# A change to a kernel

A Trainium2 kernel in raw Bass for eight cores. Each change is traced through the code before it is run; then its result is given, and at the end why.

## The inputs

The reference program's inputs, by name, type and shape, before any split over the cores:

~~~text
L0_attn_a_x: float32 [8, 2048, 1024]
L0_attn_a_Wq: float32 [1024, 1024]
L0_attn_a_Wk: float32 [1024, 1024]
L0_attn_a_Wv: float32 [1024, 1024]
L0_attn_b_norm1_w: float32 [1024]
L0_attn_b_Wq: float32 [1024, 1024]
L0_attn_b_Wk: float32 [1024, 1024]
L0_attn_b_Wv: float32 [1024, 1024]
L0_attn_b_beta_w: float32 [1024, 1]
L0_attn_b_beta_b: float32 [1]
L0_attn_b_Wo: float32 [1024, 1024]
L0_attn_b_alpha_logit: float32 [1024]
L0_attn_b_norm2_w: float32 [1024]
L0_attn_b_w_gate: float32 [1024, 2048]
L0_attn_b_w_up: float32 [1024, 2048]
L0_attn_b_w_down: float32 [2048, 1024]
L0_ffn_w_router: float32 [1024]
L0_ffn_W1: float32 [1024, 4096]
L0_ffn_b1: float32 [4096]
L0_ffn_W2: float32 [4096, 1024]
L0_ffn_b2: float32 [1024]
~~~

## The kernel

This version passes the check below. Parts that the changes do not touch are left out, as marked.

~~~python
import numpy as np
import ml_dtypes
from contextlib import ExitStack
import concourse.bass as bass
import concourse.mybir as mybir
from concourse.bass_utils import run_bass_kernel_spmd
F32 = mybir.dt.float32
BF16 = mybir.dt.bfloat16
I32 = mybir.dt.int32
AF = mybir.ActivationFunctionType
ALU = mybir.AluOpType
AX = mybir.AxisListType.X
# ... lines 13 to 16 left out
D = 1024
# ... lines 18 to 21 left out
NT = T // P
# ... lines 23 to 51 left out
SIGNALS = [
    [('a_wv0', 16), ('ab_xrl0', 64), ('ab_m_dmm', 32)],
    [('a_wv1', 16), ('ab_xrl1', 64), ('ab_m_xadd', 64)],
# ... lines 55 to 58 left out
    [('a_wv2', 16)],
# ... lines 60 to 137 left out
    [('v0_scat1', 64), ('v1_scat1', 64)],
    [('v0_scat2', 64), ('v1_scat2', 64)],
    [('v0_scat3', 64), ('v1_scat3', 64)],
    [('v0_selld0', 16), ('v1_selld0', 16)],
    [('v0_selld1', 16), ('v1_selld1', 16)],
    [('v0_selld2', 16), ('v1_selld2', 16)],
    [('v0_selld3', 16), ('v1_selld3', 16)],
    [('v0_selt', 8), ('v1_selt', 8)],
    [('v0_selev', 8), ('v1_selev', 8)],
    [('v0_meta', 1), ('v1_meta', 1)],
    [('v0_h1mm', 64), ('v1_h1mm', 64)],
# ... lines 149 to 155 stand in the diff
    [('v0_upd0', 64)],
    [('v0_upd1', 64)],
    [('ab_xst0', 16)],
    [('ab_xst1', 16)],
    [('ab_xst2', 16)],
    [('ab_xst3', 16)],
    [('zrow', 16)],
    [('v0_ldw1', 64), ('v1_ldw1', 64)],
    [('v0_ldw2', 64), ('v1_ldw2', 64)],
    [('v0_ldr', 16), ('v1_ldr', 16)],
    [('v0_ldb2', 16), ('v1_ldb2', 16)],
# ... lines 167 to 169 left out
class Mem:
# ... lines 171 to 173 left out
    def sb(self, name, shape, dtype):
        return self.es.enter_context(self.nc.sbuf_tensor(name, list(shape), dtype))
    def ps(self, name, shape, dtype=F32):
        return self.es.enter_context(self.nc.psum_tensor(name, list(shape), dtype))
# ... lines 178 to 198 left out
def emit(b, consts, cD, wD, x_all, out, sel_dram, upd_dram, y_dram):
# ... lines 200 to 208 left out
    def sem(name):
        return handles[name]
    def at(name, count):
        return bases[name] + count
    def total(name):
        return totals[name]
# ... lines 215 to 217 left out
    x_tok = b.sb('x_tok', (P, NT * D), F32)
# ... lines 219 to 231 left out
    w_sel = b.sb('w_sel', (P, 8), F32)
# ... lines 233 to 244 left out
    bn12 = mv[:, 0:12 * NT]
# ... lines 246 to 258 left out
    r_bcs = [at_kib('r_bc', (P, D), F32, 120), at_kib('r_bc1', (P, D), F32, 130.25)]
    b2_bcs = [at_kib('b2_bc', (P, D), F32, 124), at_kib('b2_bc1', (P, D), F32, 84)]
    bwk = at_kib('bwk', (P, ND * D), BF16, 100)
    bwv = at_kib('bwv', (P, ND * D), BF16, 116)
    MOD_AT = [dict(xn=0, acc=0, sel_fm=34, w1=50, sel_tok=66, h1q=66, w2=84, sdg=100, cmp=108),
              dict(xn=34, acc=34, sel_fm=0, w1=98, sel_tok=66.25, h1q=66.25, w2=114, sdg=16, cmp=24)]
    MOD_SHAPE = dict(xn=((P, NT * SELW), BF16), acc=((P, 8 * D), F32), sel_fm=((P, ND * D), BF16), w1=((P, ND * D), BF16),
# ... lines 266 to 273 left out
    def center_router(v, r_bc):
        v.tensor_reduce(out=m_red[:, 0:1], in_=r_bc[:, :], axis=AX, op=ALU.add)
        v.drain()
        v.tensor_scalar(out=m_red[:, 0:1], in0=m_red[:, 0:1], scalar1=-1.0 / D, scalar2=None, op0=ALU.mult)
        v.drain()
        v.tensor_scalar(out=r_bc[:, :], in0=r_bc[:, :], scalar1=m_red[:, 0:1], scalar2=None, op0=ALU.add)
        v.drain()
    def router_dot_tile(v, inv, tt, i):
        v.scalar_tensor_tensor(out=dot_scrs[inv][i % 2], in0=x_tok[:, tt * D:(tt + 1) * D], scalar=1.0, in1=r_bcs[inv][:, :],
                               op0=ALU.mult, op1=ALU.mult, accum_out=m_dot[:, tt:tt + 1])
        if i % 2 == 1:
            v.drain()
    def emit_attn_a():
# ... lines 287 to 319 left out
        def z_of(tt):
            return x_tok[:, (NT - 2 + tt % 2) * D:(NT - 1 + tt % 2) * D]
        def diag_no(n):
            return n // B * NPE + n % B + 1
        def ymm_no(u):
            return u // 4 * 4 + u % 4 + 1
        def diag_of(n):
            return diag[:, n % B * P:(n % B + 1) * P]
        @blk.sync
        def attn_a_sync(s):
            s.dma_start(out=upd_dram.ap()[0:1, :], in_=cD['zrow']).then_inc(sem('zrow'), 16)
# ... lines 331 to 337 stand in the diff
                    s.wait_ge(sem('a_ymm'), at('a_ymm', ymm_no(old)))
                    if old % 4 == 3:
                        s.wait_ge(sem('a_z'), at('a_z', old // 4 + 1))
                    if old % 4 == 0:
                        s.wait_ge(sem('a_ownln'), at('a_ownln', old // 4 + 1))
                tt, bi = u // 4, 2 * (u % 4)
                k = u % NSLOT
                s.dma_start(out=ring[:, 2 * k * D:2 * (k + 1) * D].rearrange('p (q d) -> p q d', q=2),
                            in_=x_all[bi:bi + 2, tt * P:(tt + 1) * P, :].rearrange('b p d -> p b d')).then_inc(sem(f'a_ld{k}'), 16)
            s.wait_ge(sem('a_ymm'), at('a_ymm', ymm_no(4 * (NT - 2) + 1)))
            s.wait_ge(sem('a_ownln'), at('a_ownln', NT - 1))
# ... lines 349 to 352 left out
        def attn_a_gpsimd(g):
# ... lines 354 to 361 left out
            for gi in range(NGRP):
                g.wait_ge(sem('a_coef'), at('a_coef', gi + 1))
                for j in range(4):
# ... lines 365 to 369 left out
                    g.tensor_scalar(out=diag_of(n), in0=cS['ident32'][:, :], scalar1=coef[:, n:n + 1], scalar2=1.0,
                                    op0=ALU.mult, op1=ALU.mult).then_inc(sem('a_diag'), 1)
# ... lines 372 to 377 left out
            g.dma_start(out=r_bcs[0][:, :], in_=wD['f_router'][0, :].partition_broadcast(P)).then_inc(sem('v0_ldr'), 16)
            g.dma_start(out=b2_bcs[0][:, :], in_=wD['fb2'][0, :].partition_broadcast(P)).then_inc(sem('v0_ldb2'), 16)
            g.dma_start(out=fb1_s[:, :], in_=wD['fb1']).then_inc(sem('ld_fb1'), 16)
            for i in range(NT - 2):
# ... lines 382 to 386 left out
                g.dma_start(out=x_tok[:, tt * D:(tt + 1) * D], in_=x_all[0, tt * P:(tt + 1) * P, :],
                            accum_op=ALU.add).then_inc(sem(f'a_xadd{i % 4}'), 16)
# ... lines 389 to 394 left out
        def attn_a_scalar(s):
            def stats(gi):
                js = [j for j in range(4) if 4 * (gi % 2) + j not in DVE_STATS]
                s.drain()
                for q, j in enumerate(js):
# ... lines 400 to 402 left out
                    s.activation(out=scr_s[:, q * D:(q + 1) * D], in_=x_tile(n), func=AF.Identity, scale=1.0 / (32.0 * D),
                                 accum_out=mv[:, 2 * n:2 * n + 1])
                s.drain()
                for q, j in enumerate(js):
                    n = 4 * gi + j
                    ii = s.activation(out=scr_s[:, q * D:(q + 1) * D], in_=x_tile(n), func=AF.Square, scale=-1.0 / 32.0,
                                      bias=mv[:, 2 * n:2 * n + 1], accum_out=mv[:, 2 * n + 1:2 * n + 2])
                ii.then_inc(sem('a_stat'), 1)
            def own_norm(tt):
# ... lines 412 to 414 left out
                s.activation(out=onmr[:, tt:tt + 1], in_=nmean[:, tt:tt + 1], func=AF.Identity, scale=orst[:, tt:tt + 1])
# ... lines 416 to 418 left out
                s.activation(out=ownln[:, :], in_=x_tile(B * tt), func=AF.Identity, scale=orst[:, tt:tt + 1],
                             bias=onmr[:, tt:tt + 1]).then_inc(sem('a_ownln'), 1)
            def z_scale(tt):
# ... lines 422 to 425 left out
                s.activation(out=z_of(tt), in_=x_tile(n), func=AF.Identity, scale=coef[:, n:n + 1]).then_inc(sem('a_z'), 1)
            def q_evict(tt):
# ... lines 428 to 430 left out
                for h in range(2):
                    ii = s.activation(out=x_tok[:, tt * D + h * 512:tt * D + (h + 1) * 512],
                                      in_=qps[:, h * 512:(h + 1) * 512], func=AF.Identity)
                ii.then_inc(sem('a_qev'), 1)
            for k, dt in enumerate((2, 3, 6, 7)):
# ... lines 436 to 439 left out
                ii = s.activation(out=scr_s[:, k % 3 * D:(k % 3 + 1) * D], in_=wv32[:, dt * D:(dt + 1) * D], func=AF.Identity,
# ... lines 441 to 453 left out
            for i in range(NT - 1):
# ... lines 455 to 462 left out
                s.activation(out=scr_s[:, 0:D], in_=x_tok[:, tt * D:(tt + 1) * D], func=AF.Identity, scale=1.0 / (32.0 * D),
                             accum_out=ag2[:, 2 * tt:2 * tt + 1])
                s.drain()
                s.activation(out=scr_s[:, D:2 * D], in_=x_tok[:, tt * D:(tt + 1) * D], func=AF.Square, scale=-1.0 / 32.0,
                             bias=ag2[:, 2 * tt:2 * tt + 1], accum_out=ag2[:, 2 * tt + 1:2 * tt + 2]).then_inc(sem('a_tstat'), 1)
        @blk.tensor
        def attn_a_tensor(t):
            t.wait_ge(sem('ld_c'), at('ld_c', total('ld_c')))
# ... lines 471 to 547 left out
        def attn_a_vector(v):
            for dt in (0, 1, 4, 5):
                if dt % 2 == 0:
                    v.wait_ge(sem(f'a_wv{dt // 2}'), at(f'a_wv{dt // 2}', 16))
                ii = v.tensor_reduce(out=wvs_col[:, dt:dt + 1], in_=wv32[:, dt * D:(dt + 1) * D], axis=AX, op=ALU.add)
            ii.then_inc(sem('a_wvsum_v'), 1)
            def tiles(gi):
                for j in range(4):
# ... lines 556 to 561 left out
                    v.scalar_tensor_tensor(out=scr_v[:, j % 2 * D:(j % 2 + 1) * D], in0=x_tile(n), scalar=1.0, in1=wvs_bc[:, :],
                                           op0=ALU.mult, op1=ALU.mult, accum_out=dotw[:, n:n + 1])
                    if 4 * (gi % 2) + j in DVE_STATS:
                        v.bn_stats(sbn[:, 0:6], x_tile(n)[:, 0:512])
                        v.bn_stats(sbn[:, 6:12], x_tile(n)[:, 512:1024])
# ... lines 567 to 570 left out
            def coefs(gi):
                c0 = 4 * gi
                v.wait_ge(sem('a_stat'), at('a_stat', gi + 1))
                v.tensor_scalar(out=inv4[:, 0:4], in0=mv[:, 2 * c0 + 1:2 * c0 + 8:2], scalar1=1e-05, scalar2=None, op0=ALU.add)
                if gi % 2 == 0:
                    tt = gi // 2
                    v.tensor_scalar(out=nmean[:, tt:tt + 1], in0=mv[:, 2 * c0:2 * c0 + 1], scalar1=-1.0, scalar2=None, op0=ALU.mult)
# ... lines 578 to 580 left out
                v.tensor_tensor(out=coef[:, c0:c0 + 4], in0=dotw[:, c0:c0 + 4], in1=inv8[:, c0:c0 + 4],
                                op=ALU.mult).then_inc(sem('a_coef'), 1)
                v.drain()
            def mean_term(tt):
                c0 = B * tt
                v.tensor_tensor(out=aw8[:, 0:B], in0=coef[:, c0:c0 + B], in1=cS['mean_scale'][:, :], op=ALU.mult)
                v.drain()
                v.scalar_tensor_tensor(out=aw8[:, B:2 * B], in0=mv[:, 2 * c0:2 * c0 + 16:2], scalar=1.0, in1=aw8[:, 0:B],
                                       op0=ALU.mult, op1=ALU.mult, accum_out=nbias[:, tt:tt + 1])
# ... lines 590 to 594 left out
            def y_finish(tt):
# ... lines 596 to 600 left out
                for h in range(2):
                    ii = v.scalar_tensor_tensor(out=y16[:, h * 512:(h + 1) * 512], in0=yps[tt % 2][:, h * 512:(h + 1) * 512],
                                                scalar=nbias[:, tt:tt + 1], in1=z_of(tt)[:, h * 512:(h + 1) * 512], op0=ALU.add, op1=ALU.add)
# ... lines 604 to 609 left out
            v.wait_ge(sem('ld_c'), at('ld_c', total('ld_c')))
            v.drain()
            for dt in range(ND):
                ii = v.tensor_scalar(out=wvd[:, dt * P:(dt + 1) * P], in0=cS['ident32'][:, :], scalar1=wvs_col[:, dt:dt + 1],
                                     scalar2=None, op0=ALU.mult)
            ii.then_inc(sem('a_wvdiag'), 1)
            v.wait_ge(sem('a_wvmm'), at('a_wvmm', 1))
            v.tensor_reduce(out=wvs_mean, in_=qps[:, :], axis=AX, op=ALU.add)
            v.drain()
            v.tensor_scalar(out=wvs_mean, in0=wvs_mean, scalar1=-1.0 / D, scalar2=None, op0=ALU.mult)
            v.drain()
            v.tensor_scalar(out=wvs_bc[:, :], in0=qps[:, :], scalar1=wvs_mean, scalar2=None, op0=ALU.add)
# ... lines 622 to 636 left out
            def router_dot(i):
# ... lines 638 to 640 left out
                router_dot_tile(v, 0, tt, i)
            v.wait_ge(sem('v0_ldr'), at('v0_ldr', 16))
            center_router(v, r_bcs[0])
            for c in range(ND):
                sc = s_fm[:, (c % 2) * T:(c % 2 + 1) * T]
                v.wait_ge(sem('a_mmm'), at('a_mmm', c + 1))
                v.tensor_tensor_scan(out=sc[:, 1:T], data0=decay[:, 1:T], data1=mps[c % 2][:, 1:T], initial=0.0,
                                     op0=ALU.mult, op1=ALU.add).then_inc(sem('a_scan'), 1)
# ... lines 649 to 651 left out
                for side in range(2):
                    tt = c + side * (NT // 2)
                    v.tensor_tensor(out=x_tok[:, tt * D:(tt + 1) * D], in0=x_tok[:, tt * D:(tt + 1) * D],
                                    in1=sc[:, side::2], op=ALU.mult).then_inc(sem('a_prod'), 1)
# ... lines 656 to 660 left out
            for side in range(2):
                tt = ND - 1 + side * (NT // 2)
                v.tensor_tensor(out=x_tok[:, tt * D:(tt + 1) * D], in0=x_tok[:, tt * D:(tt + 1) * D],
                                in1=x_last[:, side * D:(side + 1) * D], op=ALU.add).then_inc(sem('a_xsum'), 1)
# ... lines 665 to 668 left out
            router_dot_tile(v, 0, ND - 1, NT - 2)
            router_dot_tile(v, 0, NT - 1, NT - 1)
            v.bn_aggr(ag2[:, 2 * NT - 2:2 * NT], bn12[:, 12 * (NT - 1):12 * NT])
            v.drain()
            v.tensor_scalar(out=ag2[:, 2 * NT - 2:2 * NT - 1], in0=ag2[:, 2 * NT - 2:2 * NT - 1], scalar1=1.0 / 32.0, scalar2=None, op0=ALU.mult)
    def bn_tile_hook(v, tt):
        v.drain()
        v.bn_stats(bn12[:, 12 * tt:12 * tt + 6], x_tok[:, tt * D:tt * D + 512])
        v.bn_stats(bn12[:, 12 * tt + 6:12 * tt + 12], x_tok[:, tt * D + 512:(tt + 1) * D])
# ... lines 678 to 698 left out
    def norm_stats(v, j):
        v.wait_ge(sem(f'ab_xin{j}'), at(f'ab_xin{j}', 32))
        for tt in (2 * j, 2 * j + 1):
            v.bn_stats(bn12[:, 12 * tt:12 * tt + 6], x_tok[:, tt * D:tt * D + 512])
            v.bn_stats(bn12[:, 12 * tt + 6:12 * tt + 12], x_tok[:, tt * D + 512:(tt + 1) * D])
    def norm_group_roots(v, g):
        v.drain()
        for tt in range(4 * g, 4 * g + 4):
            v.bn_aggr(ag2[:, 2 * tt:2 * tt + 2], bn12[:, 12 * tt:12 * tt + 12])
        v.drain()
        var4 = ag2[:, 8 * g + 1:8 * g + 8:2]
        v.tensor_scalar(out=ab_v8[:, 8 * g:8 * g + 4], in0=var4, scalar1=1e-05, scalar2=None, op0=ALU.add)
        v.tensor_scalar(out=ab_v8[:, 8 * g + 4:8 * g + 8], in0=var4, scalar1=1.0 + 1e-06, scalar2=1e-11, op0=ALU.mult, op1=ALU.add)
# ... lines 712 to 716 left out
    def norm_scales(v, g):
# ... lines 718 to 720 left out
        v.scalar_tensor_tensor(out=ab_nb[:, 4 * g:4 * g + 4], in0=mean4, scalar=-1.0, in1=ab_sq8[:, 8 * g:8 * g + 4],
                               op0=ALU.mult, op1=ALU.mult)
        v.tensor_copy(asc[:, 4 * g:4 * g + 4], ab_sq8[:, 8 * g + 4:8 * g + 8])
        v.scalar_tensor_tensor(out=bsc[:, 4 * g:4 * g + 4], in0=mean4, scalar=-1.0, in1=ab_sq8[:, 8 * g + 4:8 * g + 8],
                               op0=ALU.mult, op1=ALU.mult).then_inc(sem('ab_asc'), 1)
    def emit_mod(inv):
        V = f'v{inv}_'
        NQ4 = FF // D
        L = mod_buf[inv]
        xn, acc, sel_fm, sel_tok, h1q, w1, w2 = (L[k] for k in ('xn', 'acc', 'sel_fm', 'sel_tok', 'h1q', 'w1', 'w2'))
        sdg, cmp_ = L['sdg'], L['cmp']
        b2_bc = b2_bcs[inv]
# ... lines 733 to 748 left out
        h2ps = [es_ps.enter_context(nc.psum_tensor(V + f'h2ps{i}', [P, 512], F32)) for i in range(4)]
        es_ps.close()
        @blk.gpsimd
        def mod_gpsimd(g):
# ... lines 753 to 758 left out
            for q in range(1, NQ4):
# ... lines 760 to 772 left out
                if inv == 0 and q == 2:
                    g.wait_ge(sem(V + 'h2ev'), at(V + 'h2ev', 16))
                    g.dma_start(out=bwv[:, :].rearrange('p (k n) -> p k n', k=ND), in_=wD['bWv'].rearrange('(k p) n -> p k n', p=P)).then_inc(sem('ab_wv_ld'), 16)
            if inv == 0:
                g.wait_ge(sem('zrow'), at('zrow', 16))
                g.wait_ge(sem(V + 'gidx'), at(V + 'gidx', 4))
                for tt in range(NT):
                    if tt < 8:
                        g.wait_ge(sem(V + f'upd{tt % 2}'), at(V + f'upd{tt % 2}', 16 * (tt // 2 + 1)))
                        g.wait_ge(sem(V + 'xln'), at(V + 'xln', tt + 1))
                    if tt == 8:
                        g.wait_ge(sem(V + 'xln'), at(V + 'xln', NT))
                    g.indirect_dma_start(out=x_tok[:, tt * D:(tt + 1) * D], out_offset=None, in_=upd_dram.ap()[0:1 + P * min(tt + 1, 8), :],
                                         in_offset=bass.IndirectOffsetOnAxis(idx_add[:, tt:tt + 1], axis=0), bounds_check=bcz_reg,
                                         oob_is_err=True, compute_op=ALU.add).then_inc(sem(f'ab_xin{tt // 2}'), 16)
# ... lines 788 to 794 stand in the diff
                g.wait_ge(sem(V + 'sadd'), at(V + 'sadd', 128))
        @blk.sync
        def mod_sync(s):
            for j in range(4):
                s.wait_ge(sem(V + f'scat{j}'), at(V + f'scat{j}', 64))
            for j in range(4):
                s.dma_start(out=sel_tok.bitcast(F32)[:, j * SELW:(j + 1) * SELW].rearrange('p (c e) -> p c e', c=2),
# ... lines 802 to 808 stand in the diff
            else:
                dv = out.rearrange('(tt p) d -> p tt d', p=P)
                xv = x_tok[:, :].rearrange('p (tt d) -> p tt d', tt=NT)
                for j in range(4):
                    s.wait_ge(sem(V + 'xln'), at(V + 'xln', 4 * (j + 1)))
                    s.dma_start(out=dv[:, 4 * j:4 * j + 4, :], in_=xv[:, 4 * j:4 * j + 4, :]).then_inc(sem(V + 'xst'), 16)
        @blk.vector
        def mod_vector(v):
            if inv == 0:
                v.wait_ge(sem('a_tstat'), at('a_tstat', NT - 1))
            v.drain()
            v.tensor_scalar(out=m_rec[:, :], in0=ag2[:, 1::2], scalar1=1e-05, scalar2=None, op0=ALU.add)
# ... lines 821 to 824 left out
            v.tensor_tensor(out=m_score[:, :], in0=m_dot[:, :], in1=st['rstd'][:, :], op=ALU.mult).then_inc(sem(V + 'score'), 1)
            v.scalar_tensor_tensor(out=st['nmr'][:, :], in0=ag2[:, 0::2], scalar=mean_f, in1=st['rstd'][:, :], op0=ALU.mult, op1=ALU.mult)
            v.tensor_scalar(out=st['rstd1'][:, :], in0=st['rstd'][:, :], scalar1=1.0, scalar2=None, op0=ALU.add).then_inc(sem(V + 'nmr'), 1)
            v.drain()
            for g in range(4):
                v.tensor_tensor(out=sdg[:, g * 512:(g + 1) * 512].rearrange('p (q t) -> p q t', q=4),
                                in0=cS['ident32'][:, :].unsqueeze(1).to_broadcast([P, 4, P]),
                                in1=m_score[:, 4 * g:4 * g + 4].unsqueeze(2).to_broadcast([P, 4, P]), op=ALU.mult).then_inc(sem(V + 'sdiag'), 1)
            v.tensor_copy(meta_i, cS['tokid'][:, :])
            def rank_step(J):
# ... lines 835 to 839 left out
                ii = v.scalar_tensor_tensor(out=cmp_[:, c0:c0 + P], in0=bc[:, J * P:(J + 1) * P], scalar=m_score[:, J:J + 1],
                                            in1=cS['mask_jlt'][:, :], op0=ALU.is_le, op1=ALU.mult, accum_out=m_a2[:, J:J + 1])
                if n > 0:
                    ii = v.tensor_scalar(out=cmp_[:, c0 + P:c0 + P + n], in0=bc[:, (J + 1) * P:T], scalar1=m_score[:, J:J + 1],
                                         scalar2=None, op0=ALU.is_le, op1=ALU.add, accum_out=m_a1[:, J:J + 1])
                ii.then_inc(sem(V + 'cmp'), 1)
            def rank_finish(g):
# ... lines 847 to 849 left out
                v.tensor_tensor(out=m_nb[:, cols], in0=m_a1[:, cols], in1=m_a2[:, cols], op=ALU.add)
                for J in range(lo, hi):
                    v.tensor_reduce(out=m_red[:, J:J + 1], in_=rk[:, J:J + 16 * J + 1:16], axis=AX, op=ALU.add)
# ... lines 853 to 855 left out
                v.scalar_tensor_tensor(out=m_flag[:, cols], in0=m_red[:, cols], scalar=-(T // 2), in1=m_nb[:, cols], op0=ALU.add, op1=ALU.is_lt)
                v.drain()
                n = min(hi + 1, NT) - lo - 1
                v.tensor_tensor_scan(out=m_cum[:, lo + 1:lo + 1 + n], data0=cS['ones32'][:, 0:n], data1=m_flag[:, lo:lo + n],
                                     initial=m_cum[:, lo:lo + 1], op0=ALU.mult, op1=ALU.add).then_inc(sem(V + 'flag'), 1)
                v.scalar_tensor_tensor(out=m_nb[:, cols], in0=m_flag[:, cols], scalar=0.0, in1=cS['tokbig'][:, cols], op0=ALU.is_equal, op1=ALU.mult)
            def place(g):
# ... lines 863 to 865 left out
                v.tensor_tensor(out=idx_tok[:, cols], in0=pos[:, cols], in1=m_nb[:, cols], op=ALU.add).then_inc(sem(V + 'idx'), 1)
                if inv == 0:
                    v.scalar_tensor_tensor(out=idx_add[:, cols], in0=pos[:, cols], scalar=1.0, in1=m_flag[:, cols],
                                           op0=ALU.add, op1=ALU.mult).then_inc(sem(V + 'gidx'), 1)
# ... lines 870 to 881 left out
                v.wait_ge(sem(V + 'selt'), at(V + 'selt', c + 1))
                v.tensor_copy(sfm[:, :, c * P:(c + 1) * P], selps[c % 2][:, :].rearrange('p (dt r) -> p dt r', dt=ND)).then_inc(sem(V + 'selev'), 1)
            for j in range(4):
                v.wait_ge(sem(V + f'selld{j}'), at(V + f'selld{j}', 16))
            v.tensor_copy(idx_sel[:, :], sel_i)
            v.tensor_copy(w_sel[:, :], sel_w).then_inc(sem(V + 'meta'), 1)
            v.wait_ge(sem(V + 'ldb2'), at(V + 'ldb2', 16))
            for m in range(64):
                q, u = divmod(m, 16)
                rt, h = divmod(u, 2)
                v.wait_ge(sem(V + 'h2mm'), at(V + 'h2mm', m + 1))
# ... lines 893 to 900 stand in the diff
        def mod_scalar(s):
            s.wait_ge(sem(V + 'inv'), at(V + 'inv', 1))
            s.activation(out=st['rstd'][:, :], in_=m_rec[:, :], func=AF.Sqrt).then_inc(sem(V + 'rstd'), 1)
            s.wait_ge(sem(V + 'score'), at(V + 'score', 1))
            s.activation(out=meta_w, in_=m_score[:, :], func=AF.Sigmoid)
            s.wait_ge(sem(V + 'nmr'), at(V + 'nmr', 1))
            for tt in range(NT):
                s.activation(out=xn[:, tt * SELW:tt * SELW + D], in_=x_tok[:, tt * D:(tt + 1) * D], func=AF.Identity,
                             scale=st['rstd'][:, tt:tt + 1], bias=st['nmr'][:, tt:tt + 1]).then_inc(sem(V + 'xn'), 1)
            for tt in range(NT):
                s.activation(out=x_tok[:, tt * D:(tt + 1) * D], in_=x_tok[:, tt * D:(tt + 1) * D], func=AF.Identity,
                             scale=st['rstd1'][:, tt:tt + 1], bias=st['nmr'][:, tt:tt + 1]).then_inc(sem(V + 'xln'), 1)
            s.wait_ge(sem('ld_fb1'), at('ld_fb1', 16))
            s.wait_ge(sem(V + 'meta'), at(V + 'meta', 1))
            for n in range(64):
                q, u = divmod(n, 16)
                h, ft = divmod(u, 8)
# ... lines 918 to 927 stand in the diff
                t.wait_ge(sem('a_scan'), at('a_scan', ND))
            else:
                t.wait_ge(sem('ab_m_xadd'), at('ab_m_xadd', total('ab_m_xadd')))
            for g in range(4):
                t.wait_ge(sem(V + 'sdiag'), at(V + 'sdiag', g + 1))
                t.matmul(bc[:, g * 512:(g + 1) * 512], lhsT=cS['ones32'][:, :], rhs=sdg[:, g * 512:(g + 1) * 512],
                         start=True, stop=True).then_inc(sem(V + 'bc'), 1)
            def positions(g):
                t.wait_ge(sem(V + 'flag'), at(V + 'flag', g + 1))
                t.matmul(pos[:, 4 * g:4 * g + 4], lhsT=cS['mask_jlt'][:, :], rhs=m_flag[:, 4 * g:4 * g + 4], start=True, stop=False)
                t.matmul(pos[:, 4 * g:4 * g + 4], lhsT=cS['ones32'][:, :], rhs=m_cum[:, 4 * g:4 * g + 4],
# ... lines 939 to 957 left out
            for q in range(NQ4):
# ... lines 959 to 971 left out
                for u in range(16):
                    m = 16 * q + u
                    rt, h = divmod(u, 2)
                    if u % 8 == 0:
                        t.wait_ge(sem(V + 'gelu'), at(V + 'gelu', 16 * q + 8 * (u // 8 + 1)))
                    if m >= 4:
                        t.wait_ge(sem(V + 'h2ev'), at(V + 'h2ev', m - 3))
                    for ff in range(8):
                        ii = t.matmul(h2ps[m % 4][:, :], lhsT=h1q[:, ff * D + rt * P:ff * D + (rt + 1) * P],
# ... lines 981 to 985 left out
    es_mtr.enter_context(nc.psum_tensor('ab_mpad', [P, T], F32))
    mtr = [es_mtr.enter_context(nc.psum_tensor(f'ab_mtr{i}', [P, D], BF16)) for i in range(2)]
    es_mtr.close()
    def m_group_sums(v, lo, hi):
        v.drain()
        for tt in range(lo, hi):
            v.bn_aggr(ag2[:, 2 * tt:2 * tt + 2], bn12[:, 12 * tt:12 * tt + 12])
        v.drain()
        v.tensor_tensor(out=ab_ms[:, lo:hi], in0=ag2[:, 2 * lo:2 * hi:2], in1=ag2[:, 2 * lo:2 * hi:2], op=ALU.mult)
        v.drain()
        v.scalar_tensor_tensor(out=ab_ms[:, lo:hi], in0=ag2[:, 2 * lo + 1:2 * hi:2], scalar=1e-06, in1=ab_ms[:, lo:hi],
                               op0=ALU.add, op1=ALU.add)
# ... lines 998 to 1003 left out
    def m_normalize(s, tt):
        if tt >= 2:
            s.wait_ge(sem('ab_m_htr'), at('ab_m_htr', tt - 1))
        s.activation(out=m_rot[tt % 2][:, :], in_=x_tok[:, tt * D:(tt + 1) * D], func=AF.Identity,
                     scale=ab_rstd[:, tt:tt + 1]).then_inc(sem('ab_m_hem'), 1)
# ... lines 1009 to 1016 left out
    def m_evict(v, tt):
        v.wait_ge(sem('ab_m_htr'), at('ab_m_htr', tt + 1))
        v.tensor_tensor(out=xfm16[:, :].rearrange('p (dt t) -> p dt t', dt=ND)[:, :, tt * P:(tt + 1) * P],
                        in0=mtr[tt % 2][:, :].rearrange('p (dt t) -> p dt t', dt=ND),
                        in1=n2w.unsqueeze(2).to_broadcast([P, ND, P]), op=ALU.mult).then_inc(sem('ab_m_hev'), 1)
    def emit_attnb():
        V = 'ab_'
# ... lines 1024 to 1031 left out
        xt16 = x_tok.bitcast(BF16)
# ... lines 1033 to 1102 left out
        def attn_b_sync(s):
            xv_ = x_tok[:, :].rearrange('p (tt d) -> p tt d', tt=NT)
# ... lines 1105 to 1111 left out
            for i in range(NT):
# ... lines 1113 to 1119 left out
                s.dma_start(out=x_tok[:, i * D:(i + 1) * D], in_=y_dram[i * P:(i + 1) * P, :]).then_inc(sem(V + f'xrl{i % 4}'), 16)
        @blk.vector
        def attn_b_vector(v):
            def h_evict(tt):
                v.wait_ge(sem(V + 'htr'), at(V + 'htr', tt + 1))
                sb, tl = divmod(tt, 4)
                v.tensor_tensor(out=h_fm[:, sb * 4096:(sb + 1) * 4096].rearrange('p (dt t) -> p dt t', dt=ND)[:, :, tl * P:(tl + 1) * P],
                                in0=htr[tt % 2][:, :].rearrange('p (dt t) -> p dt t', dt=ND),
                                in1=n1w.unsqueeze(2).to_broadcast([P, ND, P]), op=ALU.mult).then_inc(sem(V + 'hev'), 1)
# ... lines 1129 to 1150 left out
            v.tensor_scalar(out=ab_eb[:, :], in0=ab_asig[:, :], scalar1=-1.0, scalar2=1.0, op0=ALU.mult, op1=ALU.add)
# ... lines 1152 to 1154 left out
            for c in range(ND):
                v.wait_ge(sem(V + 'vmm'), at(V + 'vmm', c + 1))
                v.tensor_tensor_scan(out=v_fm[:, c * T:(c + 1) * T], data0=ab_eb[:, c:c + 1].to_broadcast([P, T]), data1=big[c % 2][:, :],
                                     initial=0.0, op0=ALU.mult, op1=ALU.add).then_inc(sem(V + 'vscan'), 1)
            v.wait_ge(sem(V + 'wo_ld'), at(V + 'wo_ld', 16))
            for dt in range(ND):
                ii = v.tensor_scalar(out=bwo[:, dt * D:(dt + 1) * D], in0=bwo[:, dt * D:(dt + 1) * D], scalar1=ab_asig[:, dt:dt + 1],
                                     scalar2=None, op0=ALU.mult)
# ... lines 1163 to 1165 left out
            for g in range(4):
                v.wait_ge(sem(V + 'dgmm'), at(V + 'dgmm', g + 1))
                for q in range(4):
                    k = 4 * g + q
                    v.scalar_tensor_tensor(out=inv_p[:, k * P:(k + 1) * P], in0=dgram[g][:, q * P:(q + 1) * P], scalar=1.0,
                                           in1=cS['ident32'][:, :], op0=ALU.mult, op1=ALU.mult, accum_out=ab_ss[:, k:k + 1])
# ... lines 1172 to 1177 left out
            v.scalar_tensor_tensor(out=ab_negc, in0=ab_q2[:, :], scalar=-1.0, in1=ab_beta[:, :], op0=ALU.mult, op1=ALU.mult)
            v.drain()
            for k in range(NT):
                ii = v.scalar_tensor_tensor(out=inv_p[:, k * P:(k + 1) * P], in0=dgram[k // 4][:, k % 4 * P:(k % 4 + 1) * P],
                                            scalar=ab_negc[:, k:k + 1], in1=cS['mask_gt'][:, :], op0=ALU.mult, op1=ALU.mult)
            ii.then_inc(sem(V + 'P0'), 1)
            v.drain()
            for g, kind, lev in INV:
                cols = slice(g * 512, (g + 1) * 512)
                k = 6 * g + lev
                if kind == 'T':
                    v.wait_ge(sem(V + 'invT'), at(V + 'invT', g + 1))
                    v.tensor_copy(inv_pt, bank0h[:, :])
                    v.tensor_tensor(out=inv_mt[:, cols].rearrange('p (q t) -> p q t', q=4), in0=bank0h[:, :].rearrange('p (q t) -> p q t', q=4),
                                    in1=cS['ident16'][:, :].unsqueeze(1).to_broadcast([P, 4, P]), op=ALU.add).then_inc(sem(V + 'invTe'), 1)
# ... lines 1193 to 1198 left out
                else:
                    v.wait_ge(sem(V + 'invC'), at(V + 'invC', k))
                    v.drain()
                    v.tensor_tensor(out=inv_mt[:, cols], in0=bankC[:, :], in1=inv_mt[:, cols], op=ALU.add).then_inc(sem(V + 'invCe'), 1)
                    if lev == 6:
                        v.drain()
                        for q in range(4):
                            kk = 4 * g + q
                            ii = v.tensor_scalar(out=inv_mt[:, kk * P:(kk + 1) * P], in0=inv_mt[:, kk * P:(kk + 1) * P],
                                                 scalar1=ab_negc[:, kk:kk + 1], scalar2=None, op0=ALU.mult)
                        if g == 3:
                            ii.then_inc(sem(V + 'MT'), 1)
            def qk_evict(I, j):
# ... lines 1212 to 1215 left out
                if j >= 4 * I:
                    ii = v.tensor_tensor(out=dst[:, jj * P:(jj + 1) * P], in0=bankQ[:, jj * P:(jj + 1) * P],
                                         in1=cS['mask_jle'][:, :], op=ALU.mult)
# ... lines 1219 to 1223 left out
            def o_add(i):
                v.wait_ge(sem(V + 'xl'), at(V + 'xl', i + 1))
                v.wait_ge(sem(V + 'omm'), at(V + 'omm', i + 1))
                for h in range(2):
                    lo = i * D + h * 512
                    ii = v.tensor_tensor(out=x_tok[:, lo:lo + 512], in0=o_ps[h][:, :], in1=x_tok[:, lo:lo + 512], op=ALU.add)
# ... lines 1230 to 1256 left out
        def attn_b_scalar(s):
            def h_tile(tt):
# ... lines 1259 to 1262 left out
                s.activation(out=m_rot[tt % 2][:, :], in_=x_tok[:, tt * D:(tt + 1) * D], func=AF.Identity,
                             scale=asc[:, tt:tt + 1], bias=bsc[:, tt:tt + 1]).then_inc(sem(V + 'hem'), 1)
            def k_evict(n):
                sb, c = divmod(n, ND)
                s.wait_ge(sem(V + 'kmm'), at(V + 'kmm', n + 1))
                s.activation(out=fm_sb(k_fm, sb, c), in_=pj[n % 4][:, :], func=AF.Identity).then_inc(sem(V + 'kev'), 1)
# ... lines 1269 to 1291 left out
            for n in range(64):
                s.wait_ge(sem(V + 'pmm'), at(V + 'pmm', n + 1))
                if n < 32:
                    tt, h = divmod(n, 2)
                    ii = s.activation(out=u_tok[:, tt * D + h * 512:tt * D + (h + 1) * 512], in_=pj[n % 4][:, :], func=AF.Identity,
                                      scale=ab_kn[:, tt:tt + 1])
                else:
                    sb, c = divmod(n - 32, ND)
                    ii = s.activation(out=fm_sb(q_fm, sb, c), in_=pj[n % 4][:, :], func=AF.Identity)
                ii.then_inc(sem(V + 'pev'), 1)
            def g_evict(I, j):
# ... lines 1303 to 1305 left out
                s.activation(out=g_tile(I, j)[:, lo:512], in_=bankG[:, lo:512], func=AF.Identity).then_inc(sem(V + 'tev0'), 1)
# ... lines 1307 to 1309 left out
            for i in range(NT):
                s.wait_ge(sem(V + 'wmm1'), at(V + 'wmm1', i + 1))
                s.activation(out=u_tok[:, i * D + 512:(i + 1) * D], in_=w_ps(i, 1)[:, :], func=AF.Identity).then_inc(sem(V + 'wev1'), 1)
# ... lines 1313 to 1321 left out
                s.activation(out=u_tok[:, i * D + 512:(i + 1) * D], in_=w_ps(i, 1)[:, :], func=AF.Identity).then_inc(sem(V + 'uev1'), 1)
                s.wait_ge(sem(V + f'xrl{i % 4}'), at(V + f'xrl{i % 4}', 16 * (i // 4 + 1)))
                s.activation(out=x_tok[:, i * D:(i + 1) * D], in_=x_tok[:, i * D:(i + 1) * D], func=AF.Identity, scale=ab_s1[:, i:i + 1],
# ... lines 1325 to 1331 left out
        def attn_b_tensor(t):
# ... lines 1333 to 1489 left out
            for i in range(NT):
# ... lines 1491 to 1500 left out
                if i == 12:
                    t.wait_ge(sem(V + 'tev0'), at(V + 'tev0', total(V + 'tev0')))
                    t.wait_ge(sem(V + 'tev1'), at(V + 'tev1', total(V + 'tev1')))
# ... lines 1504 to 1514 left out
                            kq_tile(*x)
                        t.wait_ge(sem(V + 'tev0'), at(V + 'tev0', tile_no('g', I1, 4 * I1 + 2) + 1))
                        w_first(i + 1)
            o_row(NT - 1)
    gate_t = xb16[:, 0:4096]
    prod_t = xb16[:, 4096:8192]
    def emit_mlp():
        V = 'ab_'
        NTB = NT // 4
        psA, psR = stage_psum('mlp')
        @blk.vector
# ... lines 1526 to 1540 stand in the diff
                    for ft in range(ND):
                        fi = gidx * ND + ft
                        v.wait_ge(sem(V + 'm_umm'), at(V + 'm_umm', fi + 1))
                        v.wait_ge(sem(V + 'm_sil'), at(V + 'm_sil', fi + 1))
                        v.drain()
                        ii = v.tensor_tensor(out=prod_t[:, ft * 512:(ft + 1) * 512], in0=psA[2 + ft % 2][:, 0:512], in1=gate_t[:, ft * 512:(ft + 1) * 512], op=ALU.mult)
                        ii.then_inc(sem(V + 'm_pev'), 1)
                    for ttl in range(4):
# ... lines 1549 to 1563 stand in the diff
            m_normalize(s, 14)
            for fh in range(2):
                for tb in range(NTB):
                    gidx = fh * NTB + tb
                    for ft in range(ND):
                        fi = gidx * ND + ft
                        if fi == 4:
                            m_group_root(s, 15, 16)
                            m_normalize(s, 15)
                        s.wait_ge(sem(V + 'm_gmm'), at(V + 'm_gmm', fi + 1))
                        s.drain()
                        ii = s.activation(out=gate_t[:, ft * 512:(ft + 1) * 512], in_=psA[ft % 2][:, 0:512], func=AF.Silu)
                        ii.then_inc(sem(V + 'm_sil'), 1)
        @blk.tensor
        def mlp_tensor(t):
            for fh in range(2):
                t.wait_ge(sem(V + f'wg{fh}'), at(V + f'wg{fh}', 16))
                for tb in range(NTB):
                    gidx = fh * NTB + tb
                    if fh == 0:
                        t.wait_ge(sem(V + 'm_hev'), at(V + 'm_hev', 4 * tb + 4))
                    for ft in range(ND):
# ... lines 1586 to 1588 left out
                        for dt in range(ND):
                            ii = t.matmul(psA[ft % 2][:, 0:512], lhsT=wg_buf[:, dt * D + ft * P:dt * D + (ft + 1) * P], rhs=xfm16[:, dt * T + tb * 512:dt * T + (tb + 1) * 512], start=dt == 0, stop=dt == ND - 1)
                        ii.then_inc(sem(V + 'm_gmm'), 1)
# ... lines 1592 to 1594 left out
                    if tb == 0:
                        t.wait_ge(sem(V + f'wu{fh}'), at(V + f'wu{fh}', 16))
                    for ft in range(ND):
                        fi = gidx * ND + ft
                        if fi >= 2:
                            t.wait_ge(sem(V + 'm_pev'), at(V + 'm_pev', fi - 1))
                        for dt in range(ND):
                            ii = t.matmul(psA[2 + ft % 2][:, 0:512], lhsT=wu_buf[:, dt * D + ft * P:dt * D + (ft + 1) * P], rhs=xfm16[:, dt * T + tb * 512:dt * T + (tb + 1) * 512], start=dt == 0, stop=dt == ND - 1)
                        ii.then_inc(sem(V + 'm_umm'), 1)
                    if tb == 0:
                        t.wait_ge(sem(V + f'wd{fh}'), at(V + f'wd{fh}', 16))
                    if gidx == 0:
                        t.wait_ge(sem(V + 'm_hev'), at(V + 'm_hev', NT))
                    t.wait_ge(sem(V + 'm_pev'), at(V + 'm_pev', gidx * ND + ND))
                    for ttl in range(4):
                        di = 4 * gidx + ttl
                        if di >= 2:
                            t.wait_ge(sem(V + 'm_xadd'), at(V + 'm_xadd', 2 * (di - 1)))
# ... lines 1613 to 1616 left out
                        ii.then_inc(sem(V + 'm_dmm'), 1)
        @blk.gpsimd
        def mlp_gpsimd(g):
            def load_gate(fh):
                g.dma_start(out=wg_buf[:, :].rearrange('p (k n) -> p k n', k=ND), in_=wD['b_gate'].rearrange('(k p) n -> p k n', p=P)[:, :, fh * D:(fh + 1) * D]).then_inc(sem(V + f'wg{fh}'), 16)
            def load_up(fh):
                g.dma_start(out=wu_buf[:, :].rearrange('p (k n) -> p k n', k=ND), in_=wD['b_up'].rearrange('(k p) n -> p k n', p=P)[:, :, fh * D:(fh + 1) * D]).then_inc(sem(V + f'wu{fh}'), 16)
            def load_down(fh):
                g.dma_start(out=wd_buf[:, :].rearrange('p (k n) -> p k n', k=ND), in_=wD['b_down'].rearrange('(k p) n -> p k n', p=P)[:, fh * ND:(fh + 1) * ND, :]).then_inc(sem(V + f'wd{fh}'), 16)
            g.wait_ge(sem(V + 'omm'), at(V + 'omm', 12))
            g.wait_ge(sem(V + 'tmm0'), at(V + 'tmm0', total(V + 'tmm0')))
            g.wait_ge(sem(V + 'tmm1'), at(V + 'tmm1', total(V + 'tmm1')))
            load_up(0)
            load_down(0)
            g.wait_ge(sem(V + 'wmm0'), at(V + 'wmm0', NT))
            g.wait_ge(sem(V + 'wmm1'), at(V + 'wmm1', NT))
            load_gate(0)
            g.wait_ge(sem(V + 'omm'), at(V + 'omm', NT))
            g.dma_start(out=r_bcs[1][:, :], in_=wD['f_router'][0, :].partition_broadcast(P)).then_inc(sem('v1_ldr'), 16)
            g.dma_start(out=mod_buf[1]['w1'][:, :].rearrange('p (k n) -> p k n', k=ND),
# ... lines 1637 to 1650 stand in the diff
                            accum_op=ALU.add).then_inc(sem(V + f'pk{tt % 4}'), 16)
            g.dma_start(out=b2_bcs[1][:, :], in_=wD['fb2'][0, :].partition_broadcast(P)).then_inc(sem('v1_ldb2'), 16)
    emit_attnb()
    emit_mlp()
    emit_mod(1)
_CACHE = {}
def kernel(L0_attn_a_x, L0_attn_a_Wq, L0_attn_a_Wk, L0_attn_a_Wv, L0_attn_b_norm1_w, L0_attn_b_Wq, L0_attn_b_Wk, L0_attn_b_Wv, L0_attn_b_beta_w, L0_attn_b_beta_b, L0_attn_b_Wo, L0_attn_b_alpha_logit, L0_attn_b_norm2_w, L0_attn_b_w_gate, L0_attn_b_w_up, L0_attn_b_w_down, L0_ffn_w_router, L0_ffn_W1, L0_ffn_b1, L0_ffn_W2, L0_ffn_b2):
    x = np.ascontiguousarray(np.asarray(L0_attn_a_x, dtype=np.float32))
    consts = build_consts()
    if 'nc' not in _CACHE:
        _CACHE['nc'] = build_nc()
    nc = _CACHE['nc']
    common = {'aWq': np.ascontiguousarray(L0_attn_a_Wq, dtype=np.float32), 'aWk': np.ascontiguousarray(L0_attn_a_Wk, dtype=np.float32), 'aWv': np.ascontiguousarray(L0_attn_a_Wv, dtype=np.float32), 'f_router': np.ascontiguousarray(L0_ffn_w_router, dtype=np.float32).reshape(1, D), 'fW1': np.ascontiguousarray(L0_ffn_W1, dtype=np.float32), 'fb1': np.ascontiguousarray(np.asarray(L0_ffn_b1, dtype=np.float32).reshape(FF // P, P).T), 'fW2': np.ascontiguousarray(L0_ffn_W2, dtype=np.float32), 'fb2': np.ascontiguousarray(L0_ffn_b2, dtype=np.float32).reshape(1, D), 'b_n1': np.ascontiguousarray(np.asarray(L0_attn_b_norm1_w, dtype=np.float32).reshape(D // P, P).T), 'bWq': np.ascontiguousarray(L0_attn_b_Wq, dtype=np.float32), 'bWk': np.ascontiguousarray(L0_attn_b_Wk, dtype=np.float32), 'bWv': np.ascontiguousarray(L0_attn_b_Wv, dtype=np.float32), 'b_betaw': np.ascontiguousarray(np.asarray(L0_attn_b_beta_w, dtype=np.float32).reshape(D // P, P).T), 'b_betab': np.ascontiguousarray(L0_attn_b_beta_b, dtype=np.float32).reshape(1, 1), 'bWo': np.ascontiguousarray(L0_attn_b_Wo, dtype=np.float32), 'b_alpha': np.ascontiguousarray(np.asarray(L0_attn_b_alpha_logit, dtype=np.float32).reshape(D // P, P).T), 'b_n2': np.ascontiguousarray(np.asarray(L0_attn_b_norm2_w, dtype=np.float32).reshape(D // P, P).T), 'b_gate': np.ascontiguousarray(L0_attn_b_w_gate, dtype=np.float32), 'b_up': np.ascontiguousarray(L0_attn_b_w_up, dtype=np.float32), 'b_down': np.ascontiguousarray(L0_attn_b_w_down, dtype=np.float32)}
    for nm, arr in consts.items():
        common['c_' + nm] = np.ascontiguousarray(arr)
# ... lines 1666 to 1673 left out
~~~

## The check

Each version is built for the chip and then run in the instruction-level simulator with its race detector on. The run must end, and the outputs must be finite and agree with the reference within bounds. A version can fail by a data race, a semaphore race, a deadlock, NaN or inf, wrong values, a read of memory that it has not written, or a refusal by the build. The simulator fills memory that was never written with NaN and refuses most reads of bytes that still belong to an earlier tile.

## Change 1, to the kernel above

~~~diff
--- before.py
+++ after.py
@@ -149,7 +149,7 @@
     [('v0_gelu', 64), ('v1_gelu', 64)],
     [('v0_h2mm', 64), ('v1_h2mm', 64)],
     [('v0_h2ev', 64), ('v1_h2ev', 64)],
-    [('v0_fin', 8), ('v1_fin', 8)],
+    [('v0_scl', 8), ('v1_scl', 8)],
     [('v1_sadd', 128)],
     [('v0_xln', 16), ('v1_xln', 16)],
     [('v1_xst', 64)],
@@ -331,7 +331,7 @@
             for h in range(4):
                 s.dma_start(out=wv32[:, 2 * h * D:2 * (h + 1) * D].rearrange('p (k n) -> p k n', k=2),
                             in_=wD['aWv'].rearrange('(k p) n -> p k n', p=P)[:, 2 * h:2 * h + 2, :]).then_inc(sem(f'a_wv{h}'), 16)
-            s.wait_ge(sem('a_wv2'), at('a_wv2', 16))
+            s.wait_ge(sem('a_wv1'), at('a_wv1', 16))
             for u in range(NUNIT):
                 if u >= NSLOT:
                     old = u - NSLOT
@@ -788,7 +788,7 @@
             else:
                 g.wait_ge(sem(V + 'xst'), at(V + 'xst', 64))
                 for rt in range(8):
-                    g.wait_ge(sem(V + 'fin'), at(V + 'fin', rt + 1))
+                    g.wait_ge(sem(V + 'h2ev'), at(V + 'h2ev', 48 + 2 * rt + 2))
                     g.indirect_dma_start(out=out, out_offset=bass.IndirectOffsetOnAxis(idx_sel[:, rt:rt + 1], axis=0),
                                          in_=acc[:, rt * D:(rt + 1) * D], in_offset=None, bounds_check=bc2_reg, oob_is_err=True,
                                          compute_op=ALU.add).then_inc(sem(V + 'sadd'), 16)
@@ -802,7 +802,7 @@
                             in_=selv[2 * j * P:2 * (j + 1) * P, :].rearrange('(c p) e -> p c e', p=P)).then_inc(sem(V + f'selld{j}'), 16)
             if inv == 0:
                 for rt in range(8):
-                    s.wait_ge(sem(V + 'fin'), at(V + 'fin', rt + 1))
+                    s.wait_ge(sem(V + 'h2ev'), at(V + 'h2ev', 48 + 2 * rt + 2))
                     if rt >= 2:
                         s.wait_ge(sem(V + f'upd{rt % 2}'), at(V + f'upd{rt % 2}', 16 * (rt // 2)))
                     s.dma_start(out=upd_dram.ap()[1 + rt * P:1 + (rt + 1) * P, :], in_=acc[:, rt * D:(rt + 1) * D]).then_inc(sem(V + f'upd{rt % 2}'), 16)
@@ -893,8 +893,14 @@
                 a_ = acc[:, rt * D + h * 512:rt * D + (h + 1) * 512]
                 if u == 0:
                     v.drain()
-                v.tensor_tensor(out=a_, in0=h2ps[m % 4][:, :], in1=b2_bc[:, h * 512:(h + 1) * 512] if q == 0 else a_,
-                                op=ALU.add).then_inc(sem(V + 'h2ev'), 1)
+                if q == 0:
+                    v.tensor_tensor(out=a_, in0=h2ps[m % 4][:, :], in1=b2_bc[:, h * 512:(h + 1) * 512],
+                                    op=ALU.add).then_inc(sem(V + 'h2ev'), 1)
+                else:
+                    if q == 1 and h == 0:
+                        v.wait_ge(sem(V + 'scl'), at(V + 'scl', rt + 1))
+                    v.scalar_tensor_tensor(out=a_, in0=h2ps[m % 4][:, :], scalar=w_sel[:, rt:rt + 1], in1=a_,
+                                           op0=ALU.mult, op1=ALU.add).then_inc(sem(V + 'h2ev'), 1)
                 if inv == 0 and m == 61:
                     norm_stats(v, 0)
         @blk.scalar
@@ -918,10 +924,11 @@
                 s.wait_ge(sem(V + 'h1mm'), at(V + 'h1mm', n + 1))
                 s.activation(out=h1q[:, ft * D + h * 512:ft * D + (h + 1) * 512], in_=h1ps[n % 4][:, :], func=AF.Gelu_apprx_tanh,
                              bias=fb1_s[:, q * 8 + ft:q * 8 + ft + 1]).then_inc(sem(V + 'gelu'), 1)
-            for rt in range(8):
-                s.wait_ge(sem(V + 'h2ev'), at(V + 'h2ev', 48 + 2 * rt + 2))
-                s.activation(out=acc[:, rt * D:(rt + 1) * D], in_=acc[:, rt * D:(rt + 1) * D], func=AF.Identity,
-                             scale=w_sel[:, rt:rt + 1]).then_inc(sem(V + 'fin'), 1)
+                if q == 1 and u >= 8:
+                    rt = u - 8
+                    s.wait_ge(sem(V + 'h2ev'), at(V + 'h2ev', 2 * rt + 2))
+                    s.activation(out=acc[:, rt * D:(rt + 1) * D], in_=acc[:, rt * D:(rt + 1) * D], func=AF.Identity,
+                                 scale=w_sel[:, rt:rt + 1]).then_inc(sem(V + 'scl'), 1)
         @blk.tensor
         def mod_tensor(t):
             if inv == 0:
@@ -1526,15 +1533,17 @@
         def mlp_vector(v):
             for tt in range(14, NT):
                 m_evict(v, tt)
-            def block_stats(tb):
-                for tt in range(4 * tb, 4 * tb + 4):
-                    v.wait_ge(sem(V + f'pk{tt % 4}'), at(V + f'pk{tt % 4}', 16 * (tt // 4 + 1)))
-                    v.bn_stats(bn12[:, 12 * tt:12 * tt + 6], x_tok[:, tt * D:tt * D + 512])
-                    v.bn_stats(bn12[:, 12 * tt + 6:12 * tt + 12], x_tok[:, tt * D + 512:(tt + 1) * D])
-                    router_dot_tile(v, 1, tt, tt)
+            def tile_stats(tt):
+                v.drain()
+                v.bn_stats(bn12[:, 12 * tt:12 * tt + 6], x_tok[:, tt * D:tt * D + 512])
+                v.bn_stats(bn12[:, 12 * tt + 6:12 * tt + 12], x_tok[:, tt * D + 512:(tt + 1) * D])
+                router_dot_tile(v, 1, tt, tt)
+            def block_scales(tb):
                 v.drain()
                 for tt in range(4 * tb, 4 * tb + 4):
                     v.bn_aggr(ag2[:, 2 * tt:2 * tt + 2], bn12[:, 12 * tt:12 * tt + 12])
+            v.wait_ge(sem('v1_ldr'), at('v1_ldr', 16))
+            center_router(v, r_bcs[1])
             for fh in range(2):
                 for tb in range(NTB):
                     gidx = fh * NTB + tb
@@ -1549,15 +1558,15 @@
                         v.wait_ge(sem(V + 'm_dmm'), at(V + 'm_dmm', 4 * gidx + ttl + 1))
                         v.drain()
                         tt = tb * 4 + ttl
+                        if fh == 1:
+                            v.wait_ge(sem(V + f'pk{tt % 4}'), at(V + f'pk{tt % 4}', 16 * (tt // 4 + 1)))
                         for nh in range(2):
                             src = psA[4 + ttl % 2][:, 0:512] if nh == 0 else psR[:, ttl % 2 * 512:ttl % 2 * 512 + 512]
                             v.tensor_tensor(out=x_tok[:, tt * D + nh * 512:tt * D + (nh + 1) * 512], in0=src, in1=x_tok[:, tt * D + nh * 512:tt * D + (nh + 1) * 512], op=ALU.add).then_inc(sem(V + 'm_xadd'), 1)
-                    if fh == 1 and tb == 0:
-                        v.wait_ge(sem('v1_ldr'), at('v1_ldr', 16))
-                        center_router(v, r_bcs[1])
-                    if fh == 1 and tb >= 1:
-                        block_stats(tb - 1)
-            block_stats(NTB - 1)
+                        if fh == 1:
+                            tile_stats(tt)
+                    if fh == 1:
+                        block_scales(tb)
         @blk.scalar
         def mlp_scalar(s):
             m_group_root(s, 14, 15)
@@ -1637,14 +1646,16 @@
                         in_=wD['fW1'].rearrange('(k p) n -> p k n', p=P)[:, :, 0:D]).then_inc(sem('v1_ldw1'), 16)
             g.dma_start(out=mod_buf[1]['w2'][:, :].rearrange('p (k n) -> p k n', k=ND),
                         in_=wD['fW2'].rearrange('(k p) n -> p k n', p=P)[:, 0:ND, :]).then_inc(sem('v1_ldw2'), 16)
-            g.wait_ge(sem(V + 'm_gmm'), at(V + 'm_gmm', 8 * NTB))
-            load_gate(1)
-            g.wait_ge(sem(V + 'm_umm'), at(V + 'm_umm', 8 * NTB))
-            load_up(1)
-            g.wait_ge(sem(V + 'm_dmm'), at(V + 'm_dmm', 4 * NTB))
-            load_down(1)
             for tt in range(NT):
-                g.wait_ge(sem(V + 'm_xadd'), at(V + 'm_xadd', 2 * (NT + tt + 1)))
+                if tt == NT - 4:
+                    g.wait_ge(sem(V + 'm_gmm'), at(V + 'm_gmm', 8 * NTB))
+                    load_gate(1)
+                    g.wait_ge(sem(V + 'm_umm'), at(V + 'm_umm', 8 * NTB))
+                    load_up(1)
+                if tt == NT - 1:
+                    g.wait_ge(sem(V + 'm_dmm'), at(V + 'm_dmm', 4 * NTB))
+                    load_down(1)
+                g.wait_ge(sem(V + 'm_xadd'), at(V + 'm_xadd', 2 * (tt + 1)))
                 if tt >= 4:
                     g.wait_ge(sem(V + f'pk{tt % 4}'), at(V + f'pk{tt % 4}', 16 * (tt // 4)))
                 g.dma_start(out=x_tok[:, tt * D:(tt + 1) * D], in_=y_dram[tt * P:(tt + 1) * P, :],
~~~

### Trace

1. The hunks in order.
 - SIGNALS: `v0_fin`/`v1_fin` become `v0_scl`/`v1_scl`, 8 each.
 - attn_a_sync: the wait before the ring loads moves from `a_wv2` to `a_wv1`.
 - mod_gpsimd (inv 1) and mod_sync (inv 0): the `fin` wait becomes `h2ev >= 48 + 2*rt + 2`.
 - mod_vector: for q >= 1, `acc = h2ps * w_sel + acc`, with a `scl` wait at q == 1, h == 0.
 - mod_scalar: scaling of `acc` moves from the end to n = 24..31.
 - mlp_vector: `center_router` moves ahead of the loops. `pk` is awaited before each fh = 1 add, and statistics follow each tile.
 - mlp_gpsimd: the `y_dram` accumulates into `x_tok` wait for `m_xadd` 2*(tt+1) instead of 2*(NT+tt+1). The gate/up loads move to tt = 12 and the down load to tt = 15.

2. The `a_wv1` wait. Could a ring load overwrite `wv32`? The old wait on `a_wv2` covered neither the fourth `wv32` load nor any reader, so it could not protect an overlap. The vector engine awaits `a_wv0` and `a_wv2` itself. `a_wv1` is first on its semaphore, so 16 is met by its own load; the same queue issues `ab_xrl1` on it far later. This is pacing.

3. Values in mod. The old result was w*(b2 + h0 + h1 + h2 + h3). The new one is w*(b2 + h0), then + w*h for q = 1, 2, 3, the same sum.
 - The STT takes `h2ps` from PSUM, `acc` from SBUF and a [P,1] fp32 scalar: one PSUM tensor input, which is legal.
 - `w_sel` is written by `tensor_copy` with `meta`, and the `v.drain()` at m = 0 stands before any vector read of it. The scalar engine has waited for `meta`.

4. Can `scl` deadlock? At n = 24 (q 1, u 8) the scalar engine does its gelu, then waits `h2ev` 2; at n = 31 it waits 16. The vector engine reaches 16 through m = 0..15 without any `scl` wait. At m = 16 it wants `scl` 1, and at m = 30 `scl` 8, which follows gelu 32.
 - Tensor issues the q = 1 h2 loop after the left-out h1 part. m = 16 needs gelu 24 and m = 24 needs gelu 32, neither of which needs vector work beyond m = 15. No cycle shows.
 - `acc` for rt is written at m = 2rt, 2rt+1, scaled after `h2ev` 2rt+2, and read at m = 16+2rt after `scl` rt+1. At q = 2 and 3 the `drain` at u == 0 stands before the reads. Closed.

5. Final readers of `acc`. For rt = 0 the wait is 50, met by m = 49; for rt = 7 it is 64, met by m = 63. The increments come from the vector writes themselves. `norm_stats(v, 0)` at m = 61 needs `ab_xin0` 32, which needs upd0 and upd1, hence `h2ev` 50 and 52, already reached. No self-wait. Scalar now leaves mod before the last vector adds; its first attn_b lines are left out.

6. mlp_vector, early centring. `v.wait_ge(sem('v1_ldr'), ...)` waits for a load issued after `omm` NT, before any `m_*` wait on gpsimd. No cycle. Each `center_router` step is followed by a drain.

7. `x_tok` and the early accumulate. For tt = 0 gpsimd waits `m_xadd` 2, which both halves of tile 0 in fh = 0 give. The DMA reads and writes the tile, and the vector engine at gidx 4 waits `pk0` 16 before adding.
 - For tt = 15 it waits 32, and the vector engine waits `pk3` 64.
 - Could the scalar engine still need tile 15 for `m_normalize`? `m_evict(15)` precedes every vector add and needs that normalised tile, so the read is over. Addition order changes only rounding.
 - `tile_stats` drains before `bn_stats`, and `block_scales` drains before `bn_aggr`. Closed.

8. gpsimd progress. At tt = 12 it waits `m_gmm` 32 and `m_umm` 32, then `m_xadd` 26. At tt = 15 it waits `m_dmm` 16, then `m_xadd` 32. All are fh = 0 work, which never waits `pk` or the second-half weights. The reloads follow the last fh = 0 matmul reads of each buffer. No deadlock.

9. What follows the loop on the same queue? The unchanged line is
 `g.dma_start(out=b2_bcs[1][:, :], in_=wD['fb2']...).then_inc(sem('v1_ldb2'), 16)`.
 Before the change the loop ended only after `m_xadd` 64, after every down matmul and vector add. Now the last `m_xadd` wait is 2*16 = 32, and the `pk3` wait at tt = 15 is 48. So the load is issued with all of fh = 1 still ahead. Is 84..88 KiB free then?

10. Space. `b2_bc1` is (P, D) F32 at 84: 4 KiB. mod 1's `w1` at 98..114, `w2` at 114..130 and `r_bc1` at 130.25..134.25 are loaded before this point and must survive the MLP.
 - Live through fh = 1: `xfm16`, indexed `dt * T`, 8*2048*2 B = 32 KiB. `wg_buf`, `wu_buf` and `wd_buf` are 8*1024*2 B = 16 KiB each as bf16 operands. `xb16` (gate_t and prod_t, 8192 bf16) is 16 KiB. That totals 96 KiB.
 - `x_tok` is a separate 64 KiB and fully in use. The Trainium skill's SBUF page gives about 208 KiB usable per partition after the descriptor scratch. At most 208 - 64 - 134.25 = 9.75 KiB remains outside the placed range, before constants and small tiles. None of the five buffers fits there whole.
 - Of the placed range, 98..134.25 holds only 0.25 KiB of gap. So the 96 KiB must lie almost entirely in 0..98, leaving about 2 KiB free. A 4 KiB tile at 84..88 cannot avoid one of them. The exact placements are left out, but the count leaves no room for another answer at these sizes.

11. Is any order left between that load and the buffer's users? Every candidate is used in fh = 1: `xfm16` and the weights by matmuls, gate_t by Silu writes, prod_t by vector writes and matmul reads. The load's only prior waits are fh = 0 counts, and none of those users waits `v1_ldb2`; only mod_vector does. If the overlap is `wd_buf`, `load_down(1)` was issued on the same queue a little earlier with no wait between. The DMA page says two DMAs through the same engine are not ordered without a completion wait. Every candidate is therefore an unordered overlap. The wait that used to close it was `m_xadd` 2*(NT+tt+1).

12. Weighing. The mod rewrite and the `pk` reordering hold in the printed lines. The bias load at 84 KiB, released about half an MLP too early, is unordered on every schedule. Corrupted weights or activations could also give wrong values, but the race detector should meet the unordered access first. The forecast is a data race between the `b2_bcs[1]` load and a live fh = 1 MLP buffer. The remaining doubt is the left-out placement.

Verdict before the run: it fails with a data race (chance of passing: 7 in 100).

### Result

The version failed with a data race.

~~~text
RaceCondition: Single-core race (core 0)
WRITE(gate_prod_46) without proper synchronization with prior op WRITE(b2_bc1_55) that updates v0_ldb2 to 32, but this WRITE only waited on v0_ldb2 >= 16. The prior op is SDMA packets on SWDGE queue 0 (qPoolDynamic) engines 0,1,2,3,4,5,6,7,8,9,10,11,12,13,14,15 (#107 on engine 0).
Prior Instruction I-12682 :  PL DMACopy out=[dt.float32@b2_bc1_55_set:[[1024, 128], [1, 1024]]] in=[dt.float32@fb2_set:[[0, 128], [1, 1024]]] queue=qPoolDynamic mode=Copy oob_is_err=True cce_op=AluOpType.bypass single_packet=False ant_dge_precooked=False  update:S[v0_ldb2]+=16
Current Instruction I-10799 : ACT Activation out=[dt.bfloat16@gate_prod_46_set+1024:[[8192, 128], [1, 512]]] in=[dt.float32@mlp_a0_set:[[512, 128], [1, 512]], 0, 1, 0] func=ActivationFunctionType.Silu  update:S[a_wvsum_v]++1
~~~

## Trying a fix

Steps 9 to 11 found this: `b2_bc1_55` is the `b2_bcs[1]` load, `gate_prod_46` the gate tile a later Silu writes; `v0_ldb2` to 32 is `v1_ldb2`. The load must again wait for `m_xadd` 4 * 16 = 64, behind all gate and product uses.

~~~diff
--- before.py
+++ after.py
@@ -1661,4 +1661,5 @@
                 g.dma_start(out=x_tok[:, tt * D:(tt + 1) * D], in_=y_dram[tt * P:(tt + 1) * P, :],
                             accum_op=ALU.add).then_inc(sem(V + f'pk{tt % 4}'), 16)
+            g.wait_ge(sem(V + 'm_xadd'), at(V + 'm_xadd', 4 * NT))
             g.dma_start(out=b2_bcs[1][:, :], in_=wD['fb2'][0, :].partition_broadcast(P)).then_inc(sem('v1_ldb2'), 16)
     emit_attnb()
~~~

The count 64 follows the last down matmul and add, so every Silu write and product read is over. All 16 accumulates and second-half weight loads are issued before the wait, so the adds can reach 64 and no cycle forms. No space or semaphore is added. The remaining risk is a second fault in the early accumulates, the early centring or the second mod, whose left-out placements and shared semaphores cannot be counted. Chance of passing: 85 in 100.

The patched version passed the check.

The pass confirms the one added wait, in the simulator and not on a chip. It cures the fault and keeps every part of change 1. "must again wait" is false. By the count of space, `m_pev` 64 would also do: the reported Silu write covers 2 to 3 KiB of `gate_prod` and meets the bias tile at 84..88 KiB, so `prod_t`, 8 KiB in, starts above 88 KiB. If `gate_prod` also ends by 98 KiB, where `w1` of mod 1 begins, the bias tile lies wholly in `gate_t`. Its placement is left out. `m_xadd` 64 gives up the load's overlap with the last block's down matmuls and adds. No run tested the other hunks alone.

## Why change 1 failed

The rule is in the Trainium skill's DMA page: DMA engines do not wait on semaphores, so any semaphore wait that holds a DMA back is one that its issuing sequencer meets before dispatch. Before the change the accumulate loop ended with `m_xadd` 2 * (16 + 15 + 1) = 64. That count happened to guard the next DMA too.

A chip is exposed too: bias bytes may corrupt gate values, or gate values the bias.

The trace in hindsight. The forecast before the first run was right. Steps 9 to 11 decided it: the trailing load, its lost 64, and the count of space at 84 KiB.

Step 9 is false in "with all of fh = 1 still ahead": `load_gate(1)` and `load_up(1)` are issued at tt = 12, so gate and up work of gidx 4 may already have run.

Step 11 is false in "with no wait between": waits for `m_xadd` 32 and `pk3` 48 and tile 15's accumulate stand between `load_down(1)` and the bias load, though none waits for `wd1`.

Step 10 rested on left-out placements and sizes; the message settles the buffer as `gate_prod`. The patched version showed no second fault.

To carry over. When a loop's waits are lowered so that it can start earlier, check each later DMA on the same queue that relied on the loop's last wait. Find which live buffer shares its destination bytes and which count ends that buffer's use.
